# A change to a kernel

A Trainium2 kernel in raw Bass. Each change is traced through the code before it is run; then its result is given, and at the end why.

## The inputs

From the reference program:

~~~python
kernel_name = 'mk_decoder_postln_d1_seqx_r4_3ec612'
~~~

The reference program's inputs, by name, type and shape:

~~~text
x: float32 [8, 256, 256]
ctx_1024: float32 [8, 256, 256]
L0_attn_w_qkv: float32 [256, 768]
L0_attn_b_qkv: float32 [768]
L0_attn_w_proj: float32 [256, 256]
L0_attn_b_proj: float32 [256]
L0_xattn_Wq: float32 [256, 256]
L0_xattn_Wk: float32 [256, 256]
L0_xattn_Wv: float32 [256, 256]
L0_xattn_gru_wih: float32 [768, 256]
L0_xattn_gru_whh: float32 [768, 256]
L0_xattn_gru_bih: float32 [768]
L0_xattn_gru_bhh: float32 [768]
L0_xattn_slot_norm_w: float32 [256]
L0_xattn_input_norm_w: float32 [256]
L0_ffn_expert_sel: float32 [16, 256]
L0_ffn_keys: float32 [16, 256, 64]
L0_ffn_values: float32 [16, 64, 256]
L0_ffn_route_scale: float32 [1]
~~~

## The kernel

This version passes the check below. Parts that the changes do not touch are left out, as marked.

~~~python
from contextlib import ExitStack
import concourse.bass as bass
from concourse import mybir
F32, F32R, BF16 = mybir.dt.float32, mybir.dt.float32r, mybir.dt.bfloat16
ALU = mybir.AluOpType
ACT = mybir.ActivationFunctionType
AX = mybir.AxisListType
B, T, D = 8, 256, 256
P = 128
H, DH = 16, 16
NT = T // P
NC = D // P
G3 = 3 * D
NE, EH, TOPK = 16, 64, 4
NH = NE * EH // P
ITERS = 3
PAIRS = B // 2
LN_EPS, RMS_EPS = 1e-5, 1e-6
MASKED = -1e30
HI, LO = 0, 1
PASSES = ((HI, HI), (HI, LO), (LO, HI))
HI_FIRST = ((HI, HI), (LO, HI), (HI, LO))
UNITS = 2 * ITERS
QUADS = 4 * B
LEAD = 4
TAIL = 8
K_ROWS = 2 * 3 * DH
CROSS_LINKS = UNITS * 3 + 2 * 2
EXPERT_LINKS = 2 * 11
EXPERT_LINKS_BEFORE = 9
def due(per, i, k, back=0, step=1):
    return (i * per + (1 - back) * per + k) * step
def pair_of(quad, c):
    return 2 * (quad % 4) + c
def after(engine, signal, count):
    if count > 0:
        engine.wait_ge(signal, count)
def decoder_layer(nc, x, xT, ctx, w_qkv, w_proj, wq, wk, wv, wihT, whhT, eselT, keys, values, cols, lines, out):
    stack = ExitStack()
    with stack:
        def sb(name, shape, dt=F32, where=stack):
            return where.enter_context(nc.sbuf_tensor(name, shape, dt))
        def sem(name):
            return stack.enter_context(nc.semaphore(name))
        events = []
        passed = sem("passed")
        def event(name, per, step=1):
            events.append((sem(name), per * step))
            return events[-1][0]
# ... lines 50 to 131 left out
        q_rows = nc.dram_tensor("q_rows", (B, 8, 48, NC * T), F32, kind="Internal").ap()
        k_rows = nc.dram_tensor("k_rows", (B, 8, 48, NC * T), F32, kind="Internal").ap()
# ... lines 134 to 170 left out
        bank = [stack.enter_context(nc.psum_tensor(f"bank{n}", [P, 512], F32)) for n in range(8)]
        def halves(b):
            return bank[b][:, :].rearrange("p (a n) -> p a n", a=2)
# ... lines 174 to 226 left out
        def next_link():
            links[0] += 1
            return links[0]
        BESIDE = {(0, 0): [("neg", 4, 1), ("k", 2, 2)], (0, 1): [("k", 2, 3)], (1, 1): [("yT", 2, -1)],
# ... lines 231 to 235 left out
        BOUNDS = {"neg": (0, 16), "k": (2, 8), "q": (2, 8), "v": (1, 8), "yT": (0, 8), "y": (0, 8), "pr": (0, 8), "x1T": (0, 8)}
        QUADS_AND_TAIL = range(-LEAD, QUADS + TAIL)
# ... lines 238 to 245 left out
        BESIDE_BANK, BESIDE_FREE = {}, {}
# ... lines 247 to 257 left out
        def context(j):
            cT, kT, *vg = ((0, 1, 3, 2, 0), (1, 3, 2, 4, 5))[j]
            jobs = [(("cT", j), cT, cT_lo, 2, 2 + j + 1), (("kT", j), kT, kT_lo, 2, 2 + j + 1)]
            return jobs + [(("vg", 3 * j + g), vg[g], vg_lo, 6, 6 + 3 * j + g + 1) for g in range(3)]
        def front(u):
            return [(("ss", u), 0, ms_ok, UNITS, u + 1), (("sc", u), 3, sc_ok, UNITS, u + 1), (("rb", u), 1, rb_ok, UNITS, u + 1)]
        def mid(u):
            return [(("r", u), 4, r_ok, UNITS, u + 1), (("z", u), 5, zt_ok, UNITS, u + 1), (("hn", u), 6, g_ok, UNITS, u + 1),
                    (("tt", u), 2, tt_ok, UNITS, u + 1)]
        def back(u):
            return [(("xn", u), 7, np_ok, UNITS, u + 1)]
# ... lines 269 to 277 left out
        FIRST_BANK = {("cT", 0): (0, max_ok, 3 * QUADS), ("kT", 0): (1, max_ok, 3 * QUADS),
# ... lines 279 to 284 left out
        def context_bank(key, first):
            return FIRST_BANK[key][0] if first else BANK2[key]
        EXPERT_ORDER = [("gb", 0), ("gb", 1), ("gT", 1), ("h", 4), ("gb", 2), ("h", 5), ("gb", 3), ("h", 6),
# ... lines 288 to 290 left out
        AHEAD = (("tT", 0), ("tT", 1), ("lg", 0), ("lT", 0), ("lg", 1), ("gT", 0), ("lT", 1), ("h", 0), ("h", 1), ("h", 2), ("h", 3))
        FIRST_TEXT = (1, 3)
        LAST_TEXT = (0, 2)
# ... lines 294 to 305 left out
        def split3(pe, dst, left, right, first, last):
            for n, (a, b) in enumerate(PASSES):
                mm = pe.matmul(dst, left(a), right(b), start=first and n == 0, stop=last and n == 2,
                               skip_group_check=True)
            return mm
        def transpose4(pe, b, src):
            for c in range(2):
                for t in range(2):
                    mm = pe.transpose(halves(b)[:, c, t * P:(t + 1) * P], src(t, c), ident[:, :])
            return mm
        VG_ROWS = (((0, 2, 0),), ((0, 1, 0), (1, 1, 1)), ((0, 2, 1),))
        def f32(ap):
            return ap.bitcast(F32)
# ... lines 319 to 321 left out
            def rows(w, n):
                return w.rearrange("(c p) n -> p c n", p=P)
            def load_x(n):
                after(sp, u1_ok, n - 1)
                sp.dma_start(x_in[:, n % 2, :, :], x[n, :, :].rearrange("(t p) d -> p t d", p=P)).then_inc(x_arr[n % 2], 16)
            def load_xT(pair):
                after(sp, xT_lo, 2 * pair)
                sp.dma_start(xT_in[:, :, :], rows(xT[pair, :, :], NC)).then_inc(xT_arr, 16)
            def rows_of(mem, n):
                return mem[n, :, :, :].rearrange("s (a d) w -> s d a w", a=3)
# ... lines 332 to 356 left out
            def maxima(hh):
                n, half = hh // 2, hh % 2
                sp.wait_ge(neg_ok, hh + 1)
                for e in range(2):
                    sp.dma_start(f32(q_op[K_ROWS:K_ROWS + 1, n % 2, e, 4 * half:4 * half + 4, :]),
                                 f32(negT[4 * e:4 * e + 4, hh % 2, :])).then_inc(neg_in[hh % 2], 16)
# ... lines 363 to 465 left out
            def rstd(i, var, ev, std, k, slot):
                pool.wait_ge(var, due(2, i, k))
                pool.tensor_tensor(std[:, 1, :], std[:, 0, :], half_neg[:, :], ALU.pow).then_inc(ev, 1)
            def text_lo(piece):
                pool.wait_ge(xT_hi, piece + 1)
                pool.tensor_tensor(xT_hl[:, LO, piece % 2, :], xT_in[:, piece % 2, :], f32(xT_hl[:, HI, piece % 2, :]),
                                   ALU.subtract).then_inc(xT_lo, 1)
            def residual(n):
                pool.wait_ge(x_arr[n % 2], 16 * (n // 2 + 1))
                for t in range(NT):
                    r = pool.tensor_tensor(x_in[:, n % 2, t, :], x_in[:, n % 2, t, :], bp_row[:, :], ALU.add)
                r.then_inc(xr_ok, 1)
            def causal(tile, quad, third):
                pool.wait_ge(exp_ok, 3 * quad + third + 1)
                pool.affine_select(out=tile, in_=tile, compare_op=ALU.is_ge, fill=0.0, base=0,
                                   pattern=[[0, 4], [1, P]], channel_multiplier=-1).then_inc(sel_ok, 1)
            def inverse_std(n):
                pool.wait_ge(var1, n + 1)
                pool.tensor_tensor(std1[:, n % 2, 1, :], std1[:, n % 2, 0, :], half_neg[:, :], ALU.pow).then_inc(rstd1, 1)
            def context_scale(r):
                for j in range(2):
                    pool.wait_ge(c_mean, due(2, r, 2 + j + 1))
                    pool.tensor_tensor(c_rs[:, j, :], c_ms[:, j, :], half_neg[:, :], ALU.pow).then_inc(c_rstd, 1)
            def next_slots_lo(i, j):
                pool.wait_ge(sl_hi, due(6, i, 6 + j + 1))
                pool.wait_ge(sl_ok, due(8, i, 8 + j + 1))
                pool.tensor_tensor(slots_hl[:, j, LO, :, :], slots[:, j, :, :],
                                   f32(slots_hl[:, j, HI, :, :]), ALU.subtract).then_inc(sl_lo, 1)
            def slot_norm(i, u):
                j = u % 2
                pool.wait_ge(ms_ok, due(UNITS, i, u + 1))
                pool.tensor_tensor(s_rs[:, j, :], s_ms[:, j, :], half_neg[:, :], ALU.pow).then_inc(rs_ok, 1)
# ... lines 498 to 541 left out
                def attn_lo(u):
                    j = u % 2
                    pool.wait_ge(at_hi, due(UNITS, i, u + 1))
                    pool.tensor_tensor(attn_hl[:, j, LO, :, :], attn[:, j, :, :],
                                                    f32(attn_hl[:, j, HI, :, :]), ALU.subtract).then_inc(at_lo, 1)
# ... lines 547 to 586 left out
        def _(act):
            def copy(dst, src, **kw):
                return act.activation(dst, src, ACT.Copy, **kw)
            act.wait_ge(consts, 1)
            copy(warm[:, :], mean_col[:, :])
            def text_hi(piece):
                pair, c = divmod(piece, 2)
                act.wait_ge(xT_arr, 16 * (pair + 1))
                after(act, v_mm, 2 * pair)
                copy(xT_hl[:, HI, c, :], xT_in[:, c, :]).then_inc(xT_hi, 1)
            def operand_hi(n, mm, hl, bias, hi, b):
                pair, c = divmod(n, 2)
                act.wait_ge(mm, n + 1)
                for batch in range(2):
                    after(act, rows_out[batch], 16 * 6 * pair)
                act.activation(hl[:, HI, :, c, :], halves(b), ACT.Identity, bias=bias).then_inc(hi, 1)
            def queries_hi(n, b):
                operand_hi(n, q_mm, q_hl, bq_col[:, n % 2:n % 2 + 1], q_hi, b)
            def keys_hi(n, b):
                operand_hi(n, k_mm, k_hl, bq_col[:, NC + n % 2:NC + n % 2 + 1], k_hi, b)
            def maxima_out(hh):
                act.wait_ge(neg_mm, hh + 1)
                after(act, neg_in[hh % 2], 32 * (hh // 2))
                copy(negT[:, hh % 2, :], bank[BESIDE_BANK["neg", hh, 0]][0:8, 0:T]).then_inc(neg_ok, 1)
            def exps(quad, third):
                act.wait_ge(t_mm, 3 * quad + third + 1)
                after(act, pv_mm, quad - 2)
                dst = pT1[:, quad % 3, :, :] if third == 2 else pT0[:, quad % 3, 2 * third:2 * third + 2, :]
                act.activation(dst, bank[2 + (3 * quad + third) % 2][:, :].rearrange("p (h n) -> p h n", h=4 if third == 2 else 2),
                               ACT.Exp).then_inc(exp_ok, 1)
            def heads_out(n, half):
                act.wait_ge(pv_mm, 4 * n + 2 * half + 2)
                after(act, yT_mm, 2 * n)
                copy(a_sb[:, half, :], bank[4 + half][:, :]).then_inc(a_ok, 1)
            def heads_hi(n):
                act.wait_ge(y_mm, n + 1)
                after(act, pr_mm, n)
                copy(y_hl[:, HI, :, :], halves(BESIDE_BANK["y", n, 0])).then_inc(y_hi, 1)
            def text_out(n):
                act.wait_ge(x1T_mm, n + 1)
                copy(x1T[:, :, n * T:(n + 1) * T], halves(BESIDE_BANK["x1T", n, 0])).then_inc(x1T_ok, 1)
            def context_squares(r, j):
                act.wait_ge(c_arr[j], due(1, r, 2, step=16))
                for t in range(NT):
                    ins = act.activation(junk[:, j, t, :], c_in[:, j, t, :], ACT.Square, accum_out=c_ss[:, j, t:t + 1])
                ins.then_inc(c_sq, 1)
            def context_text_hi(r, j, first=False):
                act.wait_ge(cT_mm, due(2, r, 2 + j + 1))
                act.wait_ge(vg_mm, due(6, r, 6 + 3 * j))
                copy(cT_hl[:, HI, :, :], halves(context_bank(("cT", j), first))).then_inc(cT_hi, 1)
            def context_keys_hi(r, j, first=False):
                act.wait_ge(kT_mm, due(2, r, 2 + j + 1))
                src = halves(context_bank(("kT", j), first))
                for c in range(NC):
                    ins = act.activation(kT_hl[:, j, HI, c, :], src[:, c, :], ACT.Identity, scale=slot_col[:, c:c + 1])
                ins.then_inc(kT_hi, 1)
# ... lines 643 to 650 left out
            def context_hi(r, j):
                context_keys_hi(r, j)
                for g in range(3):
                    context_values_hi(r, j, g)
            def first_slots_hi(j):
                copy(slots_hl[:, j, HI, :, :], x1T[:, :, j * T:(j + 1) * T]).then_inc(sl_hi, 1)
# ... lines 657 to 724 left out
                    elif key == (1, 0) and 0 <= 2 * period - 1 < B:
                        heads_out(2 * period - 1, 1)
                    elif key == (2, 2) and 0 <= 2 * period - 1 < B:
                        heads_hi(2 * period - 1)
                    elif key == (3, 0) and 0 <= 2 * period < B:
                        heads_out(2 * period, 0)
                    elif key == (3, 1) and 0 <= 2 * period - 2 < B:
                        text_out(2 * period - 2)
                    elif key == (4, 2) and 1 <= period + 2 < PAIRS:
                        text_hi(2 * (period + 2))
                    elif key == (5, 0) and 0 <= 2 * period < B:
                        heads_out(2 * period, 1)
                    elif key == (5, 1) and 1 <= period + 2 < PAIRS:
                        text_hi(2 * (period + 2) + 1)
                    elif key == (6, 1) and 2 <= 2 * period + 4 < B:
                        queries_hi(2 * period + 4, BESIDE_BANK["q", 2 * period + 4, 0])
                    elif key == (6, 2) and 0 <= 2 * period < B:
                        heads_hi(2 * period)
                    elif key == (7, 0) and 0 <= 2 * period + 1 < B:
                        heads_out(2 * period + 1, 0)
                    elif key == (7, 1):
                        if 0 <= 2 * period - 1 < B:
                            text_out(2 * period - 1)
                        if 2 <= 2 * period + 5 < B:
                            queries_hi(2 * period + 5, BESIDE_BANK["q", 2 * period + 5, 0])
                    if 0 <= quad < QUADS:
                        exps(quad, third)
                first_context(quad)
            act.drain().then_inc(done[1], 1)
            act.wait_ge(done[1], 4)
            def expert_text_hi(i, j, b):
                act.wait_ge(tT_mm, due(2, i, j + 1))
                act.wait_ge(h_mm, due(8, i, 4 * j + 4, back=1))
                copy(x2T_hl[:, j, HI, :, :], halves(b)).then_inc(tT_hi, 1)
            def cross(i, last=False):
                def next_slots_hi(j):
                    act.wait_ge(hn_mm, due(UNITS, i, 5 + j))
                    copy(slots_hl[:, j, HI, :, :], x1T[:, :, bass.ds((i + 1) * (2 * T) + j * T, T)]).then_inc(sl_hi, 1)
                def start(u):
                    j = u % 2
                    act.wait_ge(sl_ok, due(8, i, u + 1 if u < UNITS else 8 + 1))
                    act.wait_ge(ss_mm, due(UNITS, i, u))
                    act.activation(sq[:, :, :], slots[:, j, :, :], ACT.Square).then_inc(sq_ok, 1)
                def scale(u):
                    act.wait_ge(rb_mm, due(UNITS, i, u + 1))
                    copy(rs_bc[:, u % 2, :], bank[1][:, 0:T]).then_inc(rb_ok, 1)
                def soft(u):
                    j = u % 2
                    act.wait_ge(smax_ok, due(UNITS, i, u + 1))
                    for t in range(NT):
                        r = act.activation(attn[:, j, t, :], attn[:, j, t, :], ACT.Exp, bias=s_max[:, j, t:t + 1],
                                           accum_out=s_sum[:, j, t:t + 1])
                    r.then_inc(e_ok, 1)
                def attn_hi(u):
                    j = u % 2
                    act.wait_ge(at_ok, due(UNITS, i, u + 1))
                    copy(attn_hl[:, j, HI, :, :], attn[:, j, :, :]).then_inc(at_hi, 1)
                def reset_gate(u):
                    act.wait_ge(r_mm, due(UNITS, i, u + 1))
                    for c in range(NC):
                        r = act.activation(gate_r[:, c, :], halves(4)[:, c, :], ACT.Tanh, scale=0.5, bias=brz_col[:, c:c + 1])
                    r.then_inc(r_ok, 1)
                def gates(u):
                    act.wait_ge(np_ok, due(UNITS, i, u + 1))
                    for c in range(NC):
                        r = act.activation(cand[:, c, :], gate_r[:, c, :], ACT.Tanh, bias=bih_col[:, 2 * NC + c:2 * NC + c + 1])
                    r.then_inc(n_ok, 1)
                    act.wait_ge(z_mm, due(UNITS, i, u + 1))
                    for c in range(NC):
                        r = act.activation(gate_z[:, c, :], halves(5)[:, c, :], ACT.Tanh, scale=0.5, bias=brz_col[:, NC + c:NC + c + 1])
                    r.then_inc(zt_ok, 1)
                def slots_hi(u):
                    j = u % 2
                    if u < UNITS - 2:
                        act.wait_ge(sl_ok, due(8, i, 2 + u + 1))
                        copy(slots_hl[:, j, HI, :, :], slots[:, j, :, :]).then_inc(sl_hi, 1)
                scale(0)
                soft(0)
                start(1)
                attn_hi(0)
                for u in range(UNITS):
                    if u + 1 < UNITS:
                        scale(u + 1)
                    reset_gate(u)
                    if u + 1 < UNITS:
                        soft(u + 1)
                    gates(u)
                    if u + 2 < UNITS:
                        start(u + 2)
                    slots_hi(u)
                    if u == 3 and not last:
                        context_squares(i, 0)
                        context_squares(i, 1)
                    if last and u < 4:
                        part, staged = ((keys_hl, st_keys), (values_hl, st_values))[u // 2]
                        half = slice(u % 2 * (NC if u < 2 else NH) // 2, (u % 2 + 1) * (NC if u < 2 else NH) // 2)
                        act.wait_ge(ffn_in, 32)
                        act.wait_ge(consts, 26)
                        copy(part[:, HI, half, :], staged[:, half, :]).then_inc(ffn_hi, 1)
                    if u == 4 and not last:
                        context_text_hi(i, 0)
                    if u + 1 < UNITS:
                        attn_hi(u + 1)
                    if u == 4 and not last:
                        context_hi(i, 0)
                        context_text_hi(i, 1)
                    if u == 4 and last:
                        act.wait_ge(ffn_lo, 4)
                        expert_text_hi(0, 0, FIRST_TEXT[0])
                        expert_text_hi(0, 1, FIRST_TEXT[1])
                if not last:
                    next_slots_hi(0)
                    start(UNITS)
                    context_hi(i, 1)
                    next_slots_hi(1)
            with act.Fori(0, PAIRS - 1) as i:
                cross(i)
            cross(PAIRS - 1, last=True)
            def text(i, j, first=False):
                if first:
                    act.wait_ge(uT_mm, due(2, PAIRS - 1, 2))
                else:
                    act.wait_ge(x2_ok, due(2, PAIRS - 1, 2))
                act.wait_ge(tT_mm, due(2, i, j + 1, back=1))
                copy(x2f[:, j, :, :], x2[:, bass.ds(i * (2 * NT) + j * NT, NT), :]).then_inc(xf_ok, 1)
            def exp_logits(i, j, b):
                act.wait_ge(lT_mm, due(2, i, j + 1))
                if j:
                    act.wait_ge(gt_ok, due(2, i, 1))
                else:
                    act.wait_ge(gt_ok, due(2, i, 2, back=1))
                act.activation(prb[:, :, 0:NE], bank[b][:, 0:NT * NE].rearrange("p (t e) -> p t e", t=NT),
                               ACT.Exp, scale=-1.0).then_inc(lx_ok, 1)
            def gates_hi(i, j, b):
                act.wait_ge(gT_mm, due(2, i, j + 1))
                act.wait_ge(gb_mm, due(8, i, 4 * j + 4, back=1))
                copy(gateT_hl[0:NE, j, :], bank[b][0:NE, 0:T]).then_inc(gT_hi, 1)
            def relu(i, n):
                act.wait_ge(h_mm, due(8, i, n + 1))
                if n >= 4:
                    act.wait_ge(h_lo, due(8, i, n - 3))
                else:
                    act.wait_ge(h_lo, due(8, i, 8 + n - 3, back=1))
                act.activation(hid[:, n % 4, :, :], halves(4 + n % 2), ACT.Relu).then_inc(h_relu, 1)
            def experts(i, last, first=False):
                def hidden_hi(n):
                    j, g = n // 4, n % 4
                    act.wait_ge(h_ok, due(8, i, n + 1))
                    act.wait_ge(o_mm, due(2, i, j + 1, back=1))
                    copy(hid_hl[:, j, HI, 2 * g:2 * g + 2, :], hid[:, g, :, :]).then_inc(h_hi, 1)
                if first:
                    hidden_hi(0)
                    exp_logits(0, 1, 1)
                else:
                    gates_hi(i, 1, 1)
                    hidden_hi(0)
                relu(i, 4)
                hidden_hi(1)
                if not last:
                    text(i + 1, 0, first)
                relu(i, 5)
                hidden_hi(2)
                if not last:
                    text(i + 1, 1, first)
                relu(i, 6)
                if first:
                    gates_hi(0, 1, 1)
                hidden_hi(3)
                relu(i, 7)
                if not last:
                    expert_text_hi(i + 1, 0, 0)
                hidden_hi(4)
                hidden_hi(5)
                hidden_hi(6)
                hidden_hi(7)
                if not last:
                    expert_text_hi(i + 1, 1, 1)
                    exp_logits(i + 1, 0, 0)
                    gates_hi(i + 1, 0, 0)
                    exp_logits(i + 1, 1, 1)
                    for n in range(4):
                        relu(i + 1, n)
            relu(0, 0)
            exp_logits(0, 0, FIRST_TEXT[0])
            for n in range(1, 4):
                relu(0, n)
            gates_hi(0, 0, FIRST_TEXT[0])
            experts(0, False, True)
            with act.Fori(1, PAIRS - 1) as i:
                experts(i, False)
            experts(PAIRS - 1, True)
        @block.vector
        def _(dve):
            def sub_hi(dst, src, hi):
                return dve.tensor_tensor(dst, src, f32(hi), ALU.subtract)
            prep = [0]
            def step(ins):
                ins.then_inc(prep_dve, 1)
                prep[0] += 1
                dve.wait_ge(prep_dve, prep[0])
            def text_lo(piece):
                dve.wait_ge(xT_hi, piece + 1)
                sub_hi(xT_hl[:, LO, piece % 2, :], xT_in[:, piece % 2, :], xT_hl[:, HI, piece % 2, :]).then_inc(xT_lo, 1)
            def operand_lo(n, hl, bias, hi, lo, b):
                dve.wait_ge(hi, n + 1)
                dve.scalar_tensor_tensor(hl[:, LO, :, n % 2, :], halves(b), bias, f32(hl[:, HI, :, n % 2, :]),
                                         ALU.add, ALU.subtract).then_inc(lo, 1)
            def queries_lo(n, b):
                operand_lo(n, q_hl, bq_col[:, n % 2:n % 2 + 1], q_hi, q_lo, b)
            def keys_lo(n, b):
                operand_lo(n, k_hl, bq_col[:, NC + n % 2:NC + n % 2 + 1], k_hi, k_lo, b)
            def values_out(n, b):
                dve.wait_ge(v_mm, n + 1)
                after(dve, pv_mm, 4 * (n - 2))
                for t in range(NT):
                    r = dve.tensor_tensor(v_aug[:, n % 3, t, :, 0:DH], halves(b)[:, t, :].rearrange("p (h d) -> p h d", d=DH),
                                          bv_row[:, :].rearrange("p (h d) -> p h d", d=DH), ALU.add)
                r.then_inc(v_ok, 1)
            def maxima(quad, third):
                hh, s2 = quad // 2, quad % 2
                fill = 3 * quad + third
                dve.wait_ge(n_mm, fill + 1)
                after(dve, neg_mm, hh - 1)
                if third == 0:
                    dst = neg_max[:, hh % 2, 0, :].rearrange("p (e s c) -> p s c e", s=2, c=2)[:, s2, :, :]
                    src = bank[fill % 2][:, :].rearrange("p (c e n) -> p c e n", c=2, e=2)
                else:
                    dst = neg_max[:, hh % 2, 1, :].rearrange("p (e s c) -> p s c e", s=2, c=2)[:, s2, third - 1, :]
                    src = halves(fill % 2)
                dve.tensor_reduce(dst, src, AX.X, ALU.max, negate=True).then_inc(max_ok, 1)
            def inverse_sums(n):
                dve.wait_ge(yT_mm, 2 * n + 2)
                after(dve, yn_ok, 2 * n)
                for qt in range(NT):
                    r = dve.reciprocal(inv[:, qt, :].unsqueeze(2),
                                       bank[BESIDE_BANK["yT", n, qt]][:, :].rearrange("p (h w) -> p h w", w=2 * DH)[:, :, DH:DH + 1])
                r.then_inc(inv_ok, 1)
            def heads(n, qt):
                dve.wait_ge(inv_ok, n + 1)
                after(dve, y_mm, n)
                dve.tensor_tensor(y_nat[:, qt, :].rearrange("p (h d) -> p h d", d=DH),
                                  bank[BESIDE_BANK["yT", n, qt]][:, :].rearrange("p (h w) -> p h w", w=2 * DH)[:, :, 0:DH],
                                  inv[:, qt, :].unsqueeze(2).to_broadcast([P, H, DH]), ALU.mult).then_inc(yn_ok, 1)
            def heads_lo(n):
                dve.wait_ge(y_hi, n + 1)
                sub_hi(y_hl[:, LO, :, :], halves(BESIDE_BANK["y", n, 0]), y_hl[:, HI, :, :]).then_inc(y_lo, 1)
            def residual(n):
                dve.wait_ge(pr_mm, n + 1)
                dve.wait_ge(xr_ok, n + 1)
                after(dve, x1T_mm, n - 1)
                dve.tensor_tensor(u1[:, n % 2, :, :], halves(BESIDE_BANK["pr", n, 0]), x_in[:, n % 2, :, :], ALU.add).then_inc(u1_ok, 1)
            def variance(n):
                dve.wait_ge(u1_ok, n + 1)
                for t in range(NT):
                    ins = dve.bn_stats(stats1[:, t, :], u1[:, n % 2, t, :])
                ins.then_inc(ln1, 1)
                dve.wait_ge(ln1, 2 * n + 1)
                for t in range(NT):
                    ins = dve.bn_aggr(mv1[:, n % 2, t, :], stats1[:, t, :])
                ins.then_inc(ln1, 1)
                dve.wait_ge(ln1, 2 * n + 2)
                dve.tensor_scalar(std1[:, n % 2, 0, :], mv1[:, n % 2, :, 1], LN_EPS, None, ALU.add).then_inc(var1, 1)
            def norm(n):
                dve.wait_ge(rstd1, n + 1)
                for t in range(NT):
                    ins = dve.tensor_scalar(u1[:, n % 2, t, :], u1[:, n % 2, t, :], mv1[:, n % 2, t, 0:1], std1[:, n % 2, 1, t:t + 1],
                                            ALU.subtract, ALU.mult)
                ins.then_inc(x1_ok, 1)
            def context_mean(r):
                for j in range(2):
                    dve.wait_ge(c_sq, due(2, r, 2 + j + 1))
                    dve.tensor_scalar(c_ms[:, j, :], c_ss[:, j, :], 1.0 / D, RMS_EPS, ALU.mult, ALU.add).then_inc(c_mean, 1)
            def context_text_lo(r, j, first=False):
                dve.wait_ge(cT_hi, due(2, r, 2 + j + 1))
                sub_hi(cT_hl[:, LO, :, :], halves(context_bank(("cT", j), first)), cT_hl[:, HI, :, :]).then_inc(cT_lo, 1)
            def context_keys_lo(r, j, first=False):
                dve.wait_ge(kT_hi, due(2, r, 2 + j + 1))
                src = halves(context_bank(("kT", j), first))
                for c in range(NC):
                    ins = dve.scalar_tensor_tensor(kT_hl[:, j, LO, c, :], src[:, c, :], slot_col[:, c:c + 1],
                                                   f32(kT_hl[:, j, HI, c, :]), ALU.mult, ALU.subtract)
                ins.then_inc(kT_lo, 1)
            def context_values_lo(r, j, g, first=False):
                dve.wait_ge(vg_hi, due(6, r, 6 + 3 * j + g + 1))
                src = halves(context_bank(("vg", 3 * j + g), first))
                for row, size, t in VG_ROWS[g]:
                    rows = slice(2 * g + row, 2 * g + row + size)
                    ins = dve.scalar_tensor_tensor(vg_hl[:, j, LO, rows, :], src[:, row:row + size, :], c_rs[:, j, t:t + 1],
                                                   f32(vg_hl[:, j, HI, rows, :]), ALU.mult, ALU.subtract)
                ins.then_inc(vg_lo, 1)
            def context_lo(r, j):
                context_keys_lo(r, j)
                for g in range(3):
                    context_values_lo(r, j, g)
            def first_slots(j):
                dve.wait_ge(x1T_ok, j + 1)
                dve.wait_ge(t_mm, 3 * (QUADS - 4))
                dve.tensor_copy(slots[:, j, :, :], x1T[:, :, j * T:(j + 1) * T]).then_inc(sl_ok, 1)
            def first_context(quad):
                if quad == QUADS - 5:
                    context_mean(-1)
                elif quad == QUADS - 4:
                    context_text_lo(-1, 0, True)
                    first_slots(0)
                elif quad == QUADS - 3:
                    context_keys_lo(-1, 0, True)
                    first_slots(1)
                elif quad == QUADS - 2:
                    context_values_lo(-1, 0, 0, True)
                elif quad == QUADS - 1:
                    context_values_lo(-1, 0, 1, True)
                elif quad == QUADS:
                    context_values_lo(-1, 0, 2, True)
                    context_text_lo(-1, 1, True)
                elif quad == QUADS + 1:
                    context_keys_lo(-1, 1, True)
                    dve.wait_ge(ss_mm, due(UNITS, -1, UNITS + 1))
                    dve.tensor_scalar(s_ms[:, 0, :], bank[FIRST_BANK["ss", UNITS][0]][:, 0:NT], RMS_EPS, None, ALU.add).then_inc(ms_ok, 1)
                elif quad == QUADS + 2:
                    context_values_lo(-1, 1, 0, True)
                    dve.tensor_copy(c_now[:, :, :], c_rs[:, :, :]).then_inc(c_kept, 1)
                elif quad == QUADS + 3:
# ... lines 1047 to 1139 left out
            def layer_norm(i, chain, per, src, stats, mv, std, var, rstd, k, result, ok):
                moments(i, chain, per, src, stats, mv, std, var)
                normal(i, src, mv, std, rstd, k, result, ok)
            def normal(i, src, mv, std, rstd, k, result, ok):
                dve.wait_ge(rstd, due(2, i, k))
                for t in range(NT):
                    ins = dve.tensor_scalar(result(t), src(t), mv[:, t, 0:1], std[:, 1, t:t + 1], ALU.subtract, ALU.mult)
                ins.then_inc(ok, 1)
            def expert_text_lo(i, j, b):
                dve.wait_ge(tT_hi, due(2, i, j + 1))
                sub_hi(x2T_hl[:, j, LO, :, :], halves(b), x2T_hl[:, j, HI, :, :]).then_inc(tT_lo, 1)
            def logits(i, j, b):
                dve.wait_ge(lg_mm, due(2, i, j + 1))
                dve.tensor_copy(logT[:, j, :], bank[b][0:NE, 0:T]).then_inc(lg_ok, 1)
            def route(i, r, j):
                def linked():
                    dve.wait_ge(expert_chain, i * EXPERT_LINKS + next_link())
                dve.wait_ge(lx_ok, due(2, r, j + 1))
                dve.tensor_scalar(prb[:, :, 0:NE], prb[:, :, 0:NE], 1.0, None, ALU.add).then_inc(expert_chain, 1)
                linked()
                dve.reciprocal(prb[:, :, 0:NE], prb[:, :, 0:NE]).then_inc(expert_chain, 1)
                linked()
                dve.sem_inc(passed, 1)
                for t in range(NT):
                    ins = dve.max(top8[:, t, :], prb[:, t, 0:NE])
                ins.then_inc(expert_chain, 1)
                linked()
                dve.memset(top8[:, :, TOPK:], -1.0).then_inc(expert_chain, 1)
                linked()
                dve.sem_inc(passed, 1)
                for t in range(NT):
                    ins = dve.match_replace(prbx[:, t, :], top8[:, t, :], prb[:, t, :], 0.0)
                ins.then_inc(expert_chain, 1)
                linked()
                dve.wait_ge(gT_mm, due(2, r, 1) if j else due(2, r, 2, back=1))
                dve.tensor_tensor(gate[:, :, :], prb[:, :, 0:NE], prbx[:, :, 0:NE], ALU.subtract).then_inc(expert_chain, 1)
                linked()
                dve.tensor_reduce(gsum[:, :], gate[:, :, :], AX.X, ALU.add).then_inc(expert_chain, 1)
                linked()
                dve.tensor_scalar(gsum[:, :], gsum[:, :], 1e-9, None, ALU.max).then_inc(expert_chain, 1)
                linked()
                dve.reciprocal(ginv[:, :], gsum[:, :]).then_inc(expert_chain, 1)
                linked()
                for t in range(NT):
                    ins = dve.tensor_scalar(gate[:, t, :], gate[:, t, :], ginv[:, t:t + 1], route_col[:, 0:1], ALU.mult, ALU.mult)
                ins.then_inc(gt_ok, 1)
            def gates_lo(i, j, b):
                dve.wait_ge(gT_hi, due(2, i, j + 1))
                sub_hi(gateT_hl[32:32 + NE, j, :], bank[b][0:NE, 0:T], gateT_hl[0:NE, j, :]).then_inc(gT_lo, 1)
            def cross(i, last=False):
                links[0] = 0
                def next_slots(j):
                    dve.wait_ge(uT_mm, due(2, i, j + 1))
                    dve.tensor_copy(slots[:, j, :, :], x1T[:, :, bass.ds((i + 1) * (2 * T) + j * T, T)]).then_inc(sl_ok, 1)
                def mean_square(u):
                    j = u % 2
                    dve.wait_ge(ss_mm, due(UNITS, i, u + 1))
                    dve.tensor_scalar(s_ms[:, j, :], bank[0][:, 0:NT], RMS_EPS, None, ALU.add).then_inc(ms_ok, 1)
                def soft(u):
                    j = u % 2
                    dve.wait_ge(sc_mm, due(UNITS, i, u + 1))
                    dve.wait_ge(rb_ok, due(UNITS, i, u + 1))
                    dve.wait_ge(c_kept, due(1, i, 1))
                    for t in range(NT):
                        r = dve.scalar_tensor_tensor(attn[:, j, t, :], halves(3)[:, t, :], c_now[:, j, t:t + 1], rs_bc[:, j, :],
                                                     ALU.mult, ALU.mult)
                    r.then_inc(sc_ok, 1)
                    dve.wait_ge(sc_ok, due(UNITS, i, u + 1))
                    dve.tensor_reduce(s_max[:, j, :], attn[:, j, :, :], AX.X, ALU.max, negate=True).then_inc(smax_ok, 1)
                def soft_sum(u):
                    j = u % 2
                    dve.wait_ge(e_ok, due(UNITS, i, u + 1))
                    dve.reciprocal(s_inv[:, j, :], s_sum[:, j, :]).then_inc(z_ok, 1)
                def totals(u):
                    dve.wait_ge(tt_mm, due(UNITS, i, u + 1))
                    dve.tensor_scalar(tot[:, :], bank[2][:, 0:T], RMS_EPS, None, ALU.add).then_inc(tt_ok, 1)
                    dve.wait_ge(tt_ok, due(UNITS, i, u + 1))
                    dve.reciprocal(inv_tot[:, :], tot[:, :]).then_inc(it_ok, 1)
                def weights(u):
                    j = u % 2
                    dve.wait_ge(it_ok, due(UNITS, i, u + 1))
                    for t in range(NT):
                        r = dve.scalar_tensor_tensor(attn[:, j, t, :], attn[:, j, t, :], s_inv[:, j, t:t + 1], inv_tot[:, :],
                                                     ALU.mult, ALU.mult)
                    r.then_inc(at_ok, 1)
                def reset_gate(u):
                    dve.wait_ge(r_ok, due(UNITS, i, u + 1))
                    dve.tensor_scalar(gate_r[:, :, :], gate_r[:, :, :], 0.5, 0.5, ALU.mult, ALU.add).then_inc(cross_chain, 1)
                    dve.wait_ge(cross_chain, i * CROSS_LINKS + next_link())
                    dve.wait_ge(hn_mm, due(UNITS, i, u + 1))
                    for c in range(NC):
                        r = dve.scalar_tensor_tensor(gate_r[:, c, :], halves(6)[:, c, :], bhh_col[:, 2 * NC + c:2 * NC + c + 1],
                                                     gate_r[:, c, :], ALU.add, ALU.mult)
                    r.then_inc(g_ok, 1)
                def gates(u):
                    j = u % 2
                    dve.wait_ge(g_ok, due(UNITS, i, u + 1))
                    dve.wait_ge(xn_mm, due(UNITS, i, u + 1))
                    dve.tensor_tensor(gate_r[:, :, :], halves(7), gate_r[:, :, :], ALU.add).then_inc(np_ok, 1)
                    if last and u == UNITS - 1:
                        logits(0, 0, FIRST_TEXT[0])
                        logits(0, 1, FIRST_TEXT[1])
                    dve.wait_ge(n_ok, due(UNITS, i, u + 1))
                    dve.tensor_tensor(diff[:, :, :], slots[:, j, :, :], cand[:, :, :], ALU.subtract).then_inc(cross_chain, 1)
                    dve.wait_ge(cross_chain, i * CROSS_LINKS + next_link())
                    dve.wait_ge(zt_ok, due(UNITS, i, u + 1))
                    dve.scalar_tensor_tensor(diff[:, :, :], gate_z[:, :, :], 1.0, diff[:, :, :], ALU.add, ALU.mult).then_inc(cross_chain, 1)
                    dve.wait_ge(cross_chain, i * CROSS_LINKS + next_link())
                    dve.scalar_tensor_tensor(slots[:, j, :, :], diff[:, :, :], 0.5, cand[:, :, :], ALU.mult, ALU.add).then_inc(sl_ok, 1)
                def residual(j):
                    dve.wait_ge(sl_ok, due(8, i, 7 + j))
                    dve.tensor_tensor(slots[:, j, :, :], slots[:, j, :, :],
                                      x1T[:, :, bass.ds(i * (2 * T) + j * T, T)], ALU.add).then_inc(uu_ok, 1)
                def between(u):
                    if u < UNITS:
                        totals(u)
                    if u < UNITS:
                        weights(u)
                    if u + 1 < UNITS:
                        mean_square(u + 1)
                def norm(j):
                    dve.wait_ge(uT_mm, due(2, i, j + 1))
                    layer_norm(i, cross_chain, CROSS_LINKS, lambda t: halves(BANK2["uT", j])[:, t, :], stats2, mv2, std2, var2, rstd2, j + 1,
                               lambda t: x2[:, bass.ds(i * (2 * NT) + j * NT + t, 1), :], x2_ok)
                soft(0)
                soft_sum(0)
                between(0)
                for u in range(UNITS):
                    if u + 1 < UNITS:
                        soft(u + 1)
                    reset_gate(u)
                    if u + 1 < UNITS:
                        soft_sum(u + 1)
                    gates(u)
                    if u == 4 and not last:
                        context_text_lo(i, 0)
                    between(u + 1)
                    if u == 4 and last:
                        expert_text_lo(0, 0, FIRST_TEXT[0])
                        expert_text_lo(0, 1, FIRST_TEXT[1])
                    if u == 3 and not last:
                        context_mean(i)
                    if u == 4:
                        residual(0)
                        if not last:
                            context_lo(i, 0)
                            context_text_lo(i, 1)
                residual(1)
                if last:
                    assert links[0] == CROSS_LINKS - 4
                    links[0] = 0
                    route(0, 0, 0)
                    assert links[0] == EXPERT_LINKS_BEFORE
                    gates_lo(0, 0, FIRST_TEXT[0])
                if not last:
                    next_slots(0)
                    norm(0)
                if not last:
                    context_lo(i, 1)
                    next_slots(1)
                    dve.wait_ge(c_rstd, due(2, i, 2 + 2))
                    dve.tensor_copy(c_now[:, :, :], c_rs[:, :, :]).then_inc(c_kept, 1)
                    mean_square(UNITS)
                    norm(1)
                    assert links[0] == CROSS_LINKS
            with dve.Fori(0, PAIRS - 1) as i:
                cross(i)
            cross(PAIRS - 1, last=True)
            def last_norm(j):
                counted, links[0] = links[0], CROSS_LINKS - 4 + 2 * j
                dve.wait_ge(uT_mm, due(2, PAIRS - 1, j + 1))
                layer_norm(PAIRS - 1, cross_chain, CROSS_LINKS, lambda t: halves(LAST_TEXT[j])[:, t, :], stats2, mv2, std2, var2, rstd2,
                           j + 1, lambda t: x2[:, 2 * NT * (PAIRS - 1) + j * NT + t, :], x2_ok)
                links[0] = counted
            def experts(i, last, first=False):
                links[0] = EXPERT_LINKS_BEFORE * (1 if first else 2)
                def gated(n):
                    dve.wait_ge(h_relu, due(8, i, n + 1))
                    dve.wait_ge(gb_mm, due(8, i, n + 1))
                    dve.tensor_tensor(hid[:, n % 4, :, :], halves(6 + n % 2), hid[:, n % 4, :, :], ALU.mult).then_inc(h_ok, 1)
                gated(0)
                if not first:
                    gates_lo(i, 1, 1)
                gated(1)
                if first:
                    route(0, 0, 1)
                gated(2)
                if first:
                    gates_lo(0, 1, 1)
                gated(3)
                if first:
                    last_norm(0)
                gated(4)
                if first:
                    last_norm(1)
                gated(5)
                if not last:
                    expert_text_lo(i + 1, 0, 0)
                gated(6)
                gated(7)
                if not last:
                    logits(i + 1, 0, 0)
                    expert_text_lo(i + 1, 1, 1)
                    route(i, i + 1, 0)
                    logits(i + 1, 1, 1)
                for j in range(2):
                    if j and not last:
                        gates_lo(i + 1, 0, 0)
                    dve.wait_ge(o_mm, due(2, i, j + 1))
                    dve.wait_ge(y_ok, due(2, i, 1 if j else 2, back=1 - j))
                    dve.tensor_tensor(u3[:, :, :], halves(2 + j), x2[:, bass.ds(i * (2 * NT) + j * NT, NT), :], ALU.add).then_inc(u3_ok, 1)
                    dve.wait_ge(u3_ok, due(2, i, j + 1))
                    dve.wait_ge(stored[j], due(1, i, 1, back=1, step=16))
                    moments(i, expert_chain, EXPERT_LINKS, lambda t: u3[:, t, :], stats3, mv3, std3, var3)
                    if j and not last:
                        route(i, i + 1, 1)
                    normal(i, lambda t: u3[:, t, :], mv3, std3, rstd3, j + 1, lambda t: y_out[:, j, t, :], y_ok)
                assert last or links[0] == 2 * EXPERT_LINKS_BEFORE + EXPERT_LINKS
            experts(0, False, True)
            with dve.Fori(1, PAIRS - 1) as i:
                experts(i, False)
            experts(PAIRS - 1, True)
        @block.tensor
        def _(pe):
            def project(b, n, pair, which):
                for c in range(NC):
                    mm = split3(pe, bank[b][:, :], lambda a: wqkv_hl[:, a, which, c, n * P:(n + 1) * P],
                                lambda a: xT_hl[:, a, c, :], c == 0, c == 1)
                return mm
            def values_of(b, n):
                j = n % 2
                for t in range(NT):
                    at = j * T + t * P
                    for c in range(NC):
                        mm = split3(pe, halves(b)[:, t, :], lambda a: xT_hl[:, a, c, at:at + P],
                                    lambda a: wqkv_hl[:, a, 2, c, :], c == 0, c == 1)
                mm.then_inc(v_mm, 1)
            def natural(quad, third):
                n, fill = quad // 4, 3 * quad + third
                b = fill % 2
                if third == 0 and quad % 2 == 0:
                    pe.wait_ge(ops_in[n % 2][quad // 2 % 2], 16 * 3 * (n // 2 + 1))
                after(pe, max_ok, fill - 1)
                if third == 0:
                    for c in range(2):
                        for e in range(2):
                            pe.matmul(bank[b][:, (2 * c + e) * P:(2 * c + e + 1) * P], q_op[0:K_ROWS, n % 2, e, pair_of(quad, c), 0:P],
                                      k_op[0:K_ROWS, n % 2, pair_of(quad, c), 0:P], start=c + e == 0, stop=False, skip_group_check=True)
                    mm = pe.matmul(bank[b][:, :].rearrange("p (h n) -> p h n", h=4), ident16[:, :], mask16[:, :, :],
                                   start=False, stop=True, skip_group_check=True)
                else:
                    c = third - 1
                    for e in range(2):
                        pe.matmul(halves(b)[:, e, :], q_op[0:K_ROWS, n % 2, e, pair_of(quad, c), P:],
                                  k_op[0:K_ROWS, n % 2, pair_of(quad, c), :], start=e == 0, stop=False, skip_group_check=True)
                    mm = pe.matmul(halves(b)[:, :, P:], ident16[:, :], mask16[:, 0:2, :], start=False, stop=True, skip_group_check=True)
                mm.then_inc(n_mm, 1)
            def turned(quad, third):
                n, fill = quad // 4, 3 * quad + third
                b = 2 + fill % 2
                if third == 0 and quad % 2 == 0:
                    hh = quad // 2
                    pe.wait_ge(neg_in[hh % 2], 32 * (hh // 2 + 1))
                after(pe, exp_ok, fill - 1)
                if third < 2:
                    mm = pe.matmul(halves(b), k_op[:, n % 2, pair_of(quad, third), 0:P],
                                   q_op[:, n % 2, :, pair_of(quad, third), :], start=True, stop=True)
                else:
                    for c in range(2):
                        mm = pe.matmul(halves(b)[:, c, :].rearrange("p (e n) -> p e n", e=2), k_op[:, n % 2, pair_of(quad, c), P:],
                                       q_op[:, n % 2, :, pair_of(quad, c), P:], start=c == 0, stop=c == 1, skip_group_check=True)
                mm.then_inc(t_mm, 1)
            def heads(quad):
                n, s = divmod(quad, 4)
                b = 4 + s // 2
                if s == 0:
                    pe.wait_ge(v_ok, n + 1)
                if s % 2 == 0:
                    after(pe, a_ok, 2 * (n - 1) + s // 2 + 1)
                pe.wait_ge(sel_ok, 2 * quad + 2)
                for t in range(NT):
                    for j in range(4):
                        mm = pe.matmul(halves(b)[32 * j:32 * j + 32, s % 2, t * P:], v_aug[:, n % 3, t, 4 * s + j, :],
                                       pT0[:, quad % 3, j, :] if t == 0 else pT1[:, quad % 3, j, :],
                                       start=s % 2 == 0 and t == 0, stop=s % 2 == 1 and t == 1, skip_group_check=True)
                mm.then_inc(pv_mm, 1)
            def bank_beside(name, n, part=0):
                if BESIDE_FREE[name, n, part] is not None:
                    pe.wait_ge(*BESIDE_FREE[name, n, part])
                return BESIDE_BANK[name, n, part]
            def work_beside(name, n):
                if name == "neg":
                    b = bank_beside(name, n)
                    pe.wait_ge(max_ok, 6 * n + 6)
                    for qt in range(NT):
                        mm = pe.transpose(bank[b][0:8, qt * P:(qt + 1) * P], neg_max[:, n % 2, qt, :], ident[:, :])
                    mm.then_inc(neg_mm, 1)
                elif name in ("q", "k"):
                    b = bank_beside(name, n)
                    pe.wait_ge(xT_lo, 2 * (n // 2) + 2)
                    project(b, n % 2, n // 2, 0 if name == "q" else 1).then_inc(q_mm if name == "q" else k_mm, 1)
                elif name == "v":
                    values_of(bank_beside(name, n), n)
                elif name == "yT":
                    pe.wait_ge(a_ok, 2 * n + 2)
                    for qt in range(NT):
                        b = bank_beside(name, n, qt)
                        for s in range(4):
                            mm = pe.transpose(bank[b][:, s * P:(s + 1) * P], a_sb[:, s // 2, s % 2 * T + qt * P:s % 2 * T + (qt + 1) * P],
                                              ident[:, :])
                        mm.then_inc(yT_mm, 1)
                elif name == "y":
                    b = bank_beside(name, n)
                    pe.wait_ge(yn_ok, 2 * n + 2)
                    transpose4(pe, b, lambda t, c: y_nat[:, t, c * P:(c + 1) * P]).then_inc(y_mm, 1)
                elif name == "pr":
                    b = bank_beside(name, n)
                    pe.wait_ge(y_lo, n + 1)
                    for t in range(NT):
                        for c in range(NC):
                            mm = split3(pe, halves(b)[:, t, :], lambda a: y_hl[:, a, c, t * P:(t + 1) * P],
                                        lambda a: wproj_hl[:, a, c, :], c == 0, c == 1)
                    mm.then_inc(pr_mm, 1)
                else:
                    b = bank_beside(name, n)
                    pe.wait_ge(x1_ok, n + 1)
                    transpose4(pe, b, lambda t, c: u1[:, n % 2, t, c * P:(c + 1) * P]).then_inc(x1T_mm, 1)
            def free_bank(r, key, first):
                b, read, count = FIRST_BANK[key] if first else bank_free(jobs2, r, key)
                pe.wait_ge(read, count)
                return b
            def context_text(r, j, first=False):
                b = free_bank(r, ("cT", j), first)
                pe.wait_ge(c_arr[j], due(1, r, 2, step=16))
                transpose4(pe, b, lambda t, c: c_in[:, j, t, c * P:(c + 1) * P]).then_inc(cT_mm, 1)
            def context_keys(r, j, first=False):
                pe.wait_ge(cT_lo, due(2, r, 2 + j + 1))
                b = free_bank(r, ("kT", j), first)
                for m in range(NC):
                    for c in range(NC):
                        mm = split3(pe, halves(b)[:, m, :], lambda a: qk_w_hl[:, a, c, m * P:(m + 1) * P],
                                    lambda a: cT_hl[:, a, c, :], c == 0, c == 1)
                mm.then_inc(kT_mm, 1)
# ... lines 1483 to 1490 left out
            def context_values(r, j):
                for g in range(3):
                    context_values_of(r, j, g)
# ... lines 1494 to 1583 left out
            def text_logits(i, j, b):
                pe.wait_ge(tT_lo, due(2, i, j + 1))
                for c in range(NC):
                    mm = split3(pe, bank[b][0:NE, 0:T], lambda a: eselT_hl[:, a, c, :], lambda a: x2T_hl[:, j, a, c, :], c == 0, c == 1)
                mm.then_inc(lg_mm, 1)
# ... lines 1589 to 1594 left out
            def turned_gates(i, j, b):
                pe.wait_ge(gt_ok, due(2, i, j + 1))
                for t in range(NT):
                    mm = pe.transpose(bank[b][0:NE, t * P:(t + 1) * P], gate[:, t, :], ident[:, :])
                mm.then_inc(gT_mm, 1)
# ... lines 1600 to 1608 left out
                def start(u):
                    mean_squares(i, u)
                    scores(i, u)
                    scales(i, u)
# ... lines 1613 to 1649 left out
                def text(j):
                    b, read, count = bank_free(jobs2, i, ("uT", j), last)
                    if last and j:
                        b, read, count = LAST_TEXT[1], tt_ok, due(UNITS, i, UNITS)
                    pe.wait_ge(read, count)
                    pe.wait_ge(uu_ok, due(2, i, j + 1))
                    transpose4(pe, b, lambda c, t: slots[:, j, c, t * P:(t + 1) * P]).then_inc(uT_mm, 1)
# ... lines 1657 to 1704 left out
            def text(j):
                transpose4(pe, j, lambda t, c: x2f[:, j, t, c * P:(c + 1) * P]).then_inc(tT_mm, 1)
# ... lines 1707 to 1754 left out
    def of(name):
        return _np.asarray(inputs[name])
    def by_column(name):
        return of(name).reshape(-1, P).T
# ... lines 1759 to 1772 left out
def kernel(**inputs):
# ... lines 1774 to 1779 left out
    for name, a in laid_out(inputs).items():
        a = _np.ascontiguousarray(a)
        arrays[f"in_{name}_dram"] = a
        args[name] = nc.dram_tensor(f"in_{name}_dram", a.shape, _mybir.dt.from_np(a.dtype), kind="ExternalInput").ap()
    args["out"] = nc.dram_tensor("out_dram", (B, T, D), _mybir.dt.float32, kind="ExternalOutput").ap()
# ... lines 1785 to 1788 left out
~~~

## The check

Each version is built for the chip and then run in the instruction-level simulator with its race detector on. The run must end, and the outputs must be finite and agree with the reference within bounds. A version can fail by a data race, a semaphore race, a deadlock, NaN or inf, wrong values, a read of memory that it has not written, or a refusal by the build. The simulator fills memory that was never written with NaN and refuses most reads of bytes that still belong to an earlier tile.

## Change 1, to the kernel above

~~~diff
--- before.py
+++ after.py
@@ -872,28 +872,27 @@
                     act.wait_ge(h_ok, due(8, i, n + 1))
                     act.wait_ge(o_mm, due(2, i, j + 1, back=1))
                     copy(hid_hl[:, j, HI, 2 * g:2 * g + 2, :], hid[:, g, :, :]).then_inc(h_hi, 1)
+                hidden_hi(0)
                 if first:
-                    hidden_hi(0)
                     exp_logits(0, 1, 1)
                 else:
                     gates_hi(i, 1, 1)
-                    hidden_hi(0)
+                hidden_hi(1)
                 relu(i, 4)
-                hidden_hi(1)
                 if not last:
                     text(i + 1, 0, first)
+                hidden_hi(2)
                 relu(i, 5)
-                hidden_hi(2)
                 if not last:
                     text(i + 1, 1, first)
+                hidden_hi(3)
                 relu(i, 6)
                 if first:
                     gates_hi(0, 1, 1)
-                hidden_hi(3)
+                hidden_hi(4)
                 relu(i, 7)
                 if not last:
                     expert_text_hi(i + 1, 0, 0)
-                hidden_hi(4)
                 hidden_hi(5)
                 hidden_hi(6)
                 hidden_hi(7)
@@ -1324,10 +1323,9 @@
                 if first:
                     route(0, 0, 1)
                 gated(2)
+                gated(3)
                 if first:
                     gates_lo(0, 1, 1)
-                gated(3)
-                if first:
                     last_norm(0)
                 gated(4)
                 if first:
~~~

### Trace

1. Hunks.
 - ACT `experts`: `hidden_hi(0)` now precedes `gates_hi(i,1,1)` in non-first trips. `hidden_hi(1..4)` now precede `relu(4..7)` respectively (for 2 and 3 after `text`). Touched: `hid`, `hid_hl`, `gateT_hl`, `x2T_hl`, banks 4/5, 1 and 0, semaphores h_hi, h_relu, gT_hi, tT_hi.
 - DVE `experts`, first trip: `gated(3)` moves ahead of `gates_lo(0,1,1)`; `last_norm(0)` still follows both. Touched: `hid` slot 3, bank 7, bank 1, `gateT_hl`, h_ok, gT_lo.

2. Data hazards on `hid`. `relu(n)` overwrites slot n%4 and waits `h_lo` >= n-3. `hidden_hi(n)` waits `h_ok` >= n+1, and `gated(n)` waits `h_relu` >= n+1. For slot 0, relu(4) waits h_lo 1; `hidden_hi(0)` still stands before it on ACT. For relu(7), h_lo 4 concerns hidden 3, whose hi half is issued earlier still. The Pool body that increments h_lo is left out, but neither its count nor its slot changes. Each ACT increment keeps its own order: h_relu 5, 6, 7, 8 and h_hi 1..8. No wait acquires a different incrementer.

3. Does `hidden_hi(0)` before `gates_hi(i,1,1)` lock a middle trip, i=1? It needs h_ok 9 from gated(0), which needs relu 0 (issued at the previous trip's end) and gb 0. The printed `EXPERT_ORDER` starts gb0, gb1, gT1, h4, gb2, h5, gb3, h6. The printed gb0 and gb1 stand before gT1, and DVE puts gated(0) before `gates_lo(i,1,1)`. Thus h_ok 9 arrives without gT_hi. ACT then runs gates_hi, DVE gates_lo, gated(1), and `hidden_hi(1)` proceeds. Its o_mm wait has back=1, whose outputs DVE already consumed at the previous trip's tail.

4. Can `hidden_hi(1)`, then 2, starve the relus? hidden 1 needs gated(1), hence relu 1 and gb1. relu(4) then needs h4 and h_lo 1. hidden 2 needs gated(2): relu 2 and gb2. gb2 stands behind h4, which reuses bank 4 freed by relu(2), not by relu(5). In the first trip gated(2) also follows `route(0,0,1)`, which waits lx_ok 2 and gT_mm 1. `exp_logits(0,1,1)` is issued before `hidden_hi(1)`, and gT 0 is in `AHEAD`. Route's gt_ok 2 lets `turned_gates` for j=1 go; h4 and gb2 do not wait for it. Nothing closes a cycle.

5. `hidden_hi(3)` before relu(6), first trip. It needs h_ok 4 from gated(3). Had `gates_lo(0,1,1)` stayed ahead of gated(3), DVE would wait gT_hi 2 from a gates_hi that ACT issues only after relu(6): a cycle. The second hunk puts gated(3) first, needing only relu 3 and gb3. gb3 lies behind h5, which needs relu(3)'s release of bank 5. That question closes on `gated(3)` moving.

6. `hidden_hi(4)` before relu(7), first trip. ACT: relu(6), `gates_hi(0,1,1)`, hidden 4. gated(4) needs h_relu 5 (issued), gates_lo and last_norm(0) on DVE, and gb4 using the j=1 gates. Last_norm waits uT_mm, which ACT `text(1,0,True)` had already met before hidden 2. Its Pool rstd needs DVE's variance, no relu(7). The slot of rstd in Pool's queue is left out; a placement before h_lo 3 would already contradict relu(6) -> gates_hi -> gates_lo -> last_norm in the former order, and a later one asks nothing of relu(7) unless hidden 5 precedes it, which former gated(5) order also excludes.

7. Where gb4 stands against h7 is left out. If h7 comes first, it takes bank 5, freed by relu(5), already issued. Could next-trip logits precede gb4? They need tT_lo, and DVE issues `expert_text_lo(i+1,0,0)` only after gated(5), so gb5 and gb4 precede them. Moving hidden 4 before `expert_text_hi(i+1,0,0)` therefore adds no cycle. In middle trips gates_lo j=1 was done before gated(1), so gb4 has its operand.

8. Could PE rely on h_ok as a stand-in for the moved gates_lo? gb4's exact wait is left out. Bank 6 reuse needs only gated(2), which formerly also preceded gates_lo, so h_ok 3 could never have covered the j=1 gates; the printed gT_lo increment is the event that can. A later bank 1 write follows the same gate use if placed after gb4; its exact wait is unseen.

9. PSUM overlap: `gates_hi` and `gates_lo` on bank 1 are ordered by `dve.wait_ge(gT_hi, ...)`. gated(3) touches bank 7 while ACT may read bank 4 or 5. Relus read banks 4/5 after h_mm; gated reads 6/7. Different banks, no collision. Link counts: neither `gated` nor `gates_lo` calls `next_link`, so the assertions hold.

10. Last trip: `text` and `expert_text_hi` drop out, the remaining chain is step 4 through 7 with fewer waits. All h_hi counts reach 8.

11. Weighing: riskiest is `hidden_hi(3)` before gates_hi in the first trip, closed by `gated(3)` ahead of `gates_lo(0,1,1)`. What remains is the unseen PE and Pool waits. The forecast is a pass.

Verdict before the run: it passes the check (chance of passing: 88 in 100).

### Result

The version passed the check. It also gave the right result on a Trainium2 chip.

## Why change 1 passed

A near version deadlocked:

~~~text
DeadlockException: Deadlock detected!
simulate(): machine quiescent with 43 timeline(s) still parked — deadlock:
  core 0 I-1837: parked on SemWait { wait: SyncWait { sync_type: semaphore, id: 230, ant_name: Some("h_ok"), wait_mode: sem_ge_imm, wait_value: Some(12), wait_reg: None }, receive_overhead_ns: 4 }
  core 0 I-3417: parked on SemWait { wait: SyncWait { sync_type: semaphore, id: 225, ant_name: Some("gT_hi"), wait_mode: sem_ge_imm, wait_value: Some(4), wait_reg: None }, receive_overhead_ns: 7 }
[cut]
~~~

From that version to this one:

~~~diff
--- before.py
+++ after.py
@@ -1324,8 +1324,7 @@
                     route(0, 0, 1)
                 gated(2)
+                gated(3)
                 if first:
                     gates_lo(0, 1, 1)
-                gated(3)
-                if first:
                     last_norm(0)
                 gated(4)
~~~

The riskiest move is ACT's `hidden_hi(3)`, now issued before `relu(6)` and the first trip's `gates_hi(0, 1, 1)`. It waits `h_ok` for `due(8, 0, 4)` = 8 + 4 = 12, which `gated(3)` on DVE supplies. This version places `gated(3)` directly after `gated(2)`, ahead of `gates_lo(0, 1, 1)`. `gated(3)` waits only for `h_relu` and `gb_mm`, and needs nothing from `gates_hi(0, 1, 1)`. So ACT gets its count, runs `relu(6)` and `gates_hi(0, 1, 1)`, and then `gates_lo` can run.

The near version differs only in having `gates_lo(0, 1, 1)` before `gated(3)`. Its message shows `h_ok` waited for at 12 and `gT_hi` at 4, and `due(2, 0, 2)` = 2 + 2 = 4 is the wait in `gates_lo(0, 1, 1)`. I-1837 is likely ACT in `hidden_hi(3)` and I-3417 DVE in `gates_lo`. Each stands in its own queue before the instruction that the other needs.

The rule comes from the code's queue order and waits; the message confirms it.

The trace in hindsight. Step 5 decided it: it predicted the near version's cycle and the line that breaks it. Several totals drop the base that `due` adds. Step 3, "It needs h_ok 9": for i=1, 8 + 8 + 1 = 17. Step 4, "lx_ok 2 and gT_mm 1" and "gt_ok 2": 4, 3 and 4. Step 5, "h_ok 4" and "gT_hi 2": 12 and 4. Step 6, "h_relu 5" and "h_lo 3": 13 and 11. Steps 2, 4 and 8 drop it too. For trip 0, step 2's n-3 and n+1 are 8 + n - 3 and 8 + n + 1, "h_lo 1" in steps 2 and 4 is 9, "h_lo 4" in step 2 is 12, and "h_ok 3" in step 8 is 11; each later trip adds 8. The dependencies drawn from them in steps 2, 3, 5, 6 and 8 stand. Steps 6, 7 and 8 rested partly on left-out Pool and PE lines; the pass settles the doubts about deadlock there, and the chip run gave the right result.

To carry over. When waits are hoisted in one engine's queue, check for each that its producer on the other engine does not stand behind a wait for something the first queue issues later, and do this for the peeled first trip separately. Evaluate the threshold helper in full, base included.
